# A change to a kernel

A Trainium2 kernel in Tile. Each change is traced through the code before it is run; then its result is given, and at the end why.

## The reference

~~~python
import numpy as np
import jax
import jax.numpy as jnp
def _softmax(x, axis=-1):
    return jax.nn.softmax(x, axis=axis)
def _gelu(x):
    return jax.nn.gelu(x, approximate=True)
def _silu(x):
    return jax.nn.silu(x)
def _sigmoid(x):
    return jax.nn.sigmoid(x)
def _layernorm(x, axis=-1, eps=1e-05):
    m = jnp.mean(x, axis=axis, keepdims=True)
    v = jnp.var(x, axis=axis, keepdims=True)
    return (x - m) / jnp.sqrt(v + eps)
def _scatter_add(tgt, idx, src, axis=0):
    return tgt.at[idx].add(src)
def _segment_sum(src, seg, n):
    return jax.ops.segment_sum(src, seg, n)
kernel_name = 'mk_gnn_resnorm_d2_gnn_r8_8b49ae'
def setup_inputs(seed: int=0):
    np.random.seed(seed)
    _w = jnp.asarray
    def _rec_inputs():
        import jax
        import jax.numpy as jnp
        _gk = jax.random.key(seed)
        x = -0.000202 + 1 * jax.random.normal(jax.random.fold_in(_gk, 1), (12500, 64), jnp.float32)
        src = jax.random.randint(jax.random.fold_in(_gk, 2), (400000,), 0, 12500, jnp.int32)
        dst = jnp.minimum((12500 * jax.random.uniform(jax.random.fold_in(_gk, 3), (400000,)) ** 2.0).astype(jnp.int32), 99999)
        _o = jnp.argsort(dst, stable=True)
        src = src[_o]
        dst = dst[_o]
        edge_attr_32 = -8.62073e-06 + 0.999901 * jax.random.normal(jax.random.fold_in(_gk, 11), (400000, 32), jnp.float32)
        return (x, src, dst, edge_attr_32)
    x, src, dst, edge_attr_32 = _rec_inputs()
    def _L0_gnn_setup():
        import jax, jax.numpy as jnp
        import numpy as np
        N_NODES = 12500
        N_EDGES = 125000
        NODE_DIM = 64
        EDGE_DIM = 32
        EPS = 1e-05
        SLOPE = 0.1
        def _mlp2(v, W1, b1, W2, b2):
            h = jax.nn.leaky_relu(v @ W1 + b1, negative_slope=SLOPE)
            return h @ W2 + b2
        key = jax.random.key(seed)
        ks = jax.random.split(key, 8)
        s = 0.05
        return {'x': jax.random.normal(ks[0], (N_NODES, NODE_DIM), dtype=jnp.float32), 'edge_attr': jax.random.normal(ks[1], (N_EDGES, EDGE_DIM), dtype=jnp.float32), 'W1n': jax.random.normal(ks[2], (NODE_DIM, 2 * NODE_DIM), dtype=jnp.float32) * s, 'b1n': jnp.zeros((2 * NODE_DIM,), dtype=jnp.float32), 'W2n': jax.random.normal(ks[3], (2 * NODE_DIM, NODE_DIM), dtype=jnp.float32) * s, 'b2n': jnp.zeros((NODE_DIM,), dtype=jnp.float32), 'W1e': jax.random.normal(ks[4], (EDGE_DIM, NODE_DIM), dtype=jnp.float32) * s, 'b1e': jnp.zeros((NODE_DIM,), dtype=jnp.float32), 'W2e': jax.random.normal(ks[5], (NODE_DIM, NODE_DIM), dtype=jnp.float32) * s, 'b2e': jnp.zeros((NODE_DIM,), dtype=jnp.float32), 'res_w': jnp.ones((1,), dtype=jnp.float32), 'dp_scale': jnp.ones((1,), dtype=jnp.float32), 'gamma': jnp.ones((NODE_DIM,), dtype=jnp.float32), 'beta': jnp.zeros((NODE_DIM,), dtype=jnp.float32), 'edge_index': jax.random.randint(ks[6], (2, N_EDGES), 0, N_NODES, dtype=jnp.int64) if jax.config.jax_enable_x64 else jax.random.randint(ks[6], (2, N_EDGES), 0, N_NODES, dtype=jnp.int32)}
    _L0_gnn_all = _L0_gnn_setup()
    _L0_gnn_in = {k: v for k, v in _L0_gnn_all.items() if k in ('W1n', 'b1n', 'W2n', 'b2n', 'W1e', 'b1e', 'W2e', 'b2e', 'res_w', 'dp_scale', 'gamma', 'beta')}
    del _L0_gnn_all
    def _L1_gnn_setup():
        import jax, jax.numpy as jnp
        import numpy as np
        N = 8192
        E = 131072
        K = 2
        key = jax.random.key(seed)
        k1, k2, k3, k4 = jax.random.split(key, 4)
        x = jax.random.normal(k1, (N, 64), dtype=jnp.float32)
        edge_index = jax.random.randint(k2, (2, E), 0, N, dtype=jnp.int64)
        W = jax.random.normal(k3, (64, 64), dtype=jnp.float32) * (1.0 / np.sqrt(64))
        b = jax.random.normal(k4, (64,), dtype=jnp.float32) * 0.01
        return {'x': x, 'edge_index': edge_index, 'W': W, 'b': b}
    _L1_gnn_all = _L1_gnn_setup()
    _L1_gnn_in = {k: v for k, v in _L1_gnn_all.items() if k in ('W', 'b')}
    del _L1_gnn_all
    return {'x': x, 'src': src, 'dst': dst, 'edge_attr_32': edge_attr_32, 'L0_gnn_W1n': _L0_gnn_in['W1n'], 'L0_gnn_b1n': _L0_gnn_in['b1n'], 'L0_gnn_W2n': _L0_gnn_in['W2n'], 'L0_gnn_b2n': _L0_gnn_in['b2n'], 'L0_gnn_W1e': _L0_gnn_in['W1e'], 'L0_gnn_b1e': _L0_gnn_in['b1e'], 'L0_gnn_W2e': _L0_gnn_in['W2e'], 'L0_gnn_b2e': _L0_gnn_in['b2e'], 'L0_gnn_res_w': _L0_gnn_in['res_w'], 'L0_gnn_dp_scale': _L0_gnn_in['dp_scale'], 'L0_gnn_gamma': _L0_gnn_in['gamma'], 'L0_gnn_beta': _L0_gnn_in['beta'], 'L1_gnn_W': _L1_gnn_in['W'], 'L1_gnn_b': _L1_gnn_in['b']}
def reference(x, src, dst, edge_attr_32, L0_gnn_W1n, L0_gnn_b1n, L0_gnn_W2n, L0_gnn_b2n, L0_gnn_W1e, L0_gnn_b1e, L0_gnn_W2e, L0_gnn_b2e, L0_gnn_res_w, L0_gnn_dp_scale, L0_gnn_gamma, L0_gnn_beta, L1_gnn_W, L1_gnn_b):
    import jax
    import jax.numpy as jnp
    def _L0_gnn_ref(x, edge_attr, W1n, b1n, W2n, b2n, W1e, b1e, W2e, b2e, res_w, dp_scale, gamma, beta, edge_index):
        import jax, jax.numpy as jnp
        import numpy as np
        N_NODES = 12500
        N_EDGES = 125000
        NODE_DIM = 64
        EDGE_DIM = 32
        EPS = 1e-05
        SLOPE = 0.1
        def _mlp2(v, W1, b1, W2, b2):
            h = jax.nn.leaky_relu(v @ W1 + b1, negative_slope=SLOPE)
            return h @ W2 + b2
        num_nodes = x.shape[0]
        x_t = _mlp2(x, W1n, b1n, W2n, b2n)
        e_t = _mlp2(edge_attr, W1e, b1e, W2e, b2e)
        src, dst = (edge_index[0], edge_index[1])
        msgs = x_t[src] * e_t * dp_scale
        aggregated = jax.ops.segment_sum(msgs, dst, num_segments=num_nodes)
        out = x + aggregated * res_w
        mu = jnp.mean(out, axis=-1, keepdims=True)
        var = jnp.mean(jnp.square(out - mu), axis=-1, keepdims=True)
        return (out - mu) * jax.lax.rsqrt(var + EPS) * gamma + beta
    def _L1_gnn_ref(x, edge_index, W, b):
        import jax, jax.numpy as jnp
        import numpy as np
        N = 8192
        E = 131072
        K = 2
        n = x.shape[0]
        loops = jnp.arange(n, dtype=edge_index.dtype)
        row = jnp.concatenate([edge_index[0], loops])
        col = jnp.concatenate([edge_index[1], loops])
        deg = jax.ops.segment_sum(jnp.ones_like(col, dtype=x.dtype), col, num_segments=n)
        deg_inv_sqrt = jnp.where(deg > 0, jax.lax.rsqrt(jnp.maximum(deg, 1e-12)), 0.0).astype(x.dtype)
        edge_weight = deg_inv_sqrt[row] * deg_inv_sqrt[col]
        h = x
        for _ in range(K):
            msgs = edge_weight[:, None] * h[col]
            h = jax.ops.segment_sum(msgs, row, num_segments=n)
        out = h @ W.T + b
        return out
    edge_index = jnp.stack([src, dst])
    x = _layernorm(x + _L0_gnn_ref(x, edge_attr_32, L0_gnn_W1n, L0_gnn_b1n, L0_gnn_W2n, L0_gnn_b2n, L0_gnn_W1e, L0_gnn_b1e, L0_gnn_W2e, L0_gnn_b2e, L0_gnn_res_w, L0_gnn_dp_scale, L0_gnn_gamma, L0_gnn_beta, edge_index), axis=-1)
    x = _layernorm(x + _L1_gnn_ref(x, edge_index, L1_gnn_W, L1_gnn_b), axis=-1)
    return x
_drawn_inputs = setup_inputs
def setup_inputs(seed=0):
    import zlib
    import numpy as np
    out = dict(_drawn_inputs(seed))
    spreads = {'L0_gnn_b1n': (0.0, 0.1),
     'L0_gnn_b2n': (0.0, 0.1),
     'L0_gnn_b1e': (0.0, 0.1),
     'L0_gnn_b2e': (0.0, 0.1),
     'L0_gnn_gamma': (1.0, 0.2),
     'L0_gnn_beta': (0.0, 0.1)}
    factors = {'L1_gnn_b': 4.86}
    for name, (base, spread) in spreads.items():
        noise = np.random.default_rng([zlib.crc32(name.encode()), seed]).standard_normal(out[name].shape)
        drawn = base * np.exp(spread * noise) if base else spread * noise
        out[name] = jnp.asarray(drawn.astype(out[name].dtype))
    for name, factor in factors.items():
        out[name] = (out[name] * factor).astype(out[name].dtype)
    return out
~~~

## The kernel

This version passes the check below. Parts that the changes do not touch are left out, as marked.

~~~python
import math
from contextlib import ExitStack
import numpy as np
import concourse.bass as bass
import concourse.tile as tile
from concourse import mybir
from concourse.bass import ds
from concourse.masks import make_identity
from concourse._compat import with_exitstack
F32 = mybir.dt.float32
BF16 = mybir.dt.bfloat16
FP8 = mybir.dt.float8e4
I16 = mybir.dt.int16
I32 = mybir.dt.int32
AF = mybir.ActivationFunctionType
ALU = mybir.AluOpType
AX = mybir.AxisListType
PSUM = bass.MemoryType.PSUM
P = 128
N = 12500
E = 400000
D = 64
ED = 32
H = 2 * D
EPS = 1e-5
SLOPE = 0.1
MAGIC = 12582912.0
SCC = 3
QC = 4 * SCC
NCH = E // P
NQ = -(-NCH // QC)
EPAD = NQ * QC * P
SEGQ = 16
NSEG = -(-NQ // SEGQ)
SEGC = SEGQ * QC
REL = 32
PAD_DST = 30000
NW = -(-N // P)
NPAD = NW * P
LASTK = N - (NW - 1) * P
RING = 7
LNW = 4
FA = 32
FB = 391
PITCH = FA * FB
NBLK = N // 4
Z = 5.5
ER = 128
NRUN = E // ER
NCAND = 36
EXT = 130
STG = 8
MAXDUP = 16
NBIG = 48
SC = 512
NSC = -(-PITCH // SC)
def _share(n):
    return math.sqrt(n / N)
def _plan_slots():
    cost = {1: 249, 2: 267, 4: 302}
    blocks = []
    for k in range(NBLK):
        best = None
        for w in (1, 2, 4):
            caps = []
            for g in range(4 // w):
                n = 4 * k + g * w
                p = _share(n + w) - _share(n)
                m = E * p
                caps.append(math.ceil((m + Z * math.sqrt(m * (1 - p))) / P))
            c = cost[w] * sum(caps)
            if best is None or c < best[0]:
                best = (c, w, caps)
        blocks.append(best)
    return blocks
def _plan_windows():
    res = []
    for q in range(NQ):
        lo_e, hi_e = q * QC * P, min((q + 1) * QC * P, E)
        def node(e, s):
            p = e / E
            p = min(max(p + s * 6.0 * math.sqrt(max(p * (1 - p), 0.0) / E), 0.0), 1.0)
            return min(N * p * p + s * 0.5, N - 1)
        res.append((int(max(node(lo_e, -1), 0) // P), int(node(hi_e, 1) // P)))
    return res
BLOCKS = _plan_slots()
QWIN = _plan_windows()
SGS = []
_hi = NW
for _n in (14, 14, 14, 14, 14, 12, 8, 4, 3, 1):
    SGS.append((_hi - _n, _hi))
# ... lines 92 to 98 stand in the diff
HT = 4
TROWS = NPAD + P
def _slot_tables():
    slots = []
    for k in range(NBLK - 1, -1, -1):
        _, w, caps = BLOCKS[k]
        for g in range(4 // w):
            for j in range(caps[g]):
                slots.append((k, w, g, j, j == caps[g] - 1))
    return slots
SLOTS = _slot_tables()
NSB = -(-len(SLOTS) // P)
SB4 = 4
NSBP = -(-NSB // SB4) * SB4
def _first_run(n):
    p = _share(n)
    e = E * p - 6.5 * math.sqrt(E * p * (1 - p)) - 2
    return min(max(int(e // ER), 0), NRUN - NCAND)
def slot_runs():
    r = np.zeros((NSBP * P,), np.int64)
    for i, (k, w, g, _, _) in enumerate(SLOTS):
        r[i] = _first_run(4 * k + g * w)
    return r.reshape(NSBP, P).T[:, :, None] + np.arange(NCAND)
def shape_tables():
    t = np.full((NSBP * P,), 20000.0, np.float32)
    j = np.zeros((NSBP * P,), np.float32)
    e = np.zeros((NSBP * P,), np.float32)
    for i, (k, w, g, jj, last) in enumerate(SLOTS):
        base = 4 * k + g * w
        t[i] = base
        j[i] = P * jj
        e[i] = base + w if last else 0.0
    tabs = [np.ascontiguousarray(v.reshape(NSBP, P).T) for v in (t, j, e)]
    first = slot_runs()[:, :, 0]
    used = tabs[0] < N
    tabs.append((first - 1).astype(np.float32))
    tabs.append(np.where(used & (first > 0), 0.5, -1.0).astype(np.float32))
    tabs.append(
        np.where(used & (first < NRUN - NCAND), NCAND - 0.5, NCAND + 1.0).astype(
            np.float32
        )
    )
    lo = np.array([[P * a for a, _ in QWIN]], np.float32)
    hi = np.array([[P * (b + 1) - 1 for _, b in QWIN]], np.float32)
    return tabs + [lo, hi]
@with_exitstack
def tile_fast(
    ctx: ExitStack,
    tc: tile.TileContext,
    flag: bass.AP,
    xpad: bass.AP,
    xT: bass.AP,
    srcs: bass.AP,
    dsts: bass.AP,
    dstn: bass.AP,
    base: bass.AP,
    base4: bass.AP,
    qlo: bass.AP,
    qhi: bass.AP,
    runs: bass.AP,
    cand: bass.AP,
    edges: bass.AP,
    slotT: bass.AP,
    slotJ: bass.AP,
    slotE: bass.AP,
    slotR: bass.AP,
    slotLo: bass.AP,
    slotHi: bass.AP,
    winlo: bass.AP,
    winhi: bass.AP,
    srcrow: bass.AP,
    ea: bass.AP,
    W1n: bass.AP,
    b1n: bass.AP,
    W2n: bass.AP,
    b2n: bass.AP,
    W1e: bass.AP,
    b1e: bass.AP,
    W2e: bass.AP,
    b2e: bass.AP,
# ... lines 179 to 186 left out
):
    nc = tc.nc
    xt_tab = tc.dram_tile([NPAD, D], F32, name="xt_tab")
    x1_tab = tc.dram_tile([P, NW, D], F32, name="x1_tab")
# ... lines 191 to 194 left out
    hop_tab = [tc.dram_tile([TROWS, D], F32, name=f"hop_tab{t}") for t in range(HT)]
# ... lines 196 to 198 left out
    keep = ctx.enter_context(tc.tile_pool(name="keep", bufs=1))
    gp = keep.tile([P, NW, 3, D], BF16, name="gp")
    hacc = keep.tile([P, NW, D], F32, name="hacc")
    dis = keep.tile([P, NW], F32, name="dis")
# ... lines 203 to 216 left out
    with tc.tile_pool(name="srch", bufs=2) as srch, tc.tile_pool(
        name="srch1", bufs=1
    ) as srch1, tc.tile_pool(name="ps0", bufs=4, space=PSUM) as ps0:
# ... lines 220 to 234 left out
        XC = 7 * P
# ... lines 236 to 249 left out
        with tc.high_priority():
            nc.vector.tensor_tensor(
                lt, cd, sT[:, :, None].to_broadcast([P, NSBP, NCAND]), op=ALU.is_lt
# ... lines 253 to 264 left out
        for c in range(0, NPAD // 2, XC):
            for h in range(2):
# ... lines 267 to 283 left out
                po = ps0.tile([P, XC // P, D], F32, name="po0")
                for i in range(XC // P):
                    nc.tensor.matmul(
                        po[:, i, :],
# ... lines 288 to 293 left out
                mlp_done = nc.vector.tensor_add(
                    xt, po, b2nt[:, None, :].to_broadcast([P, XC // P, D])
# ... lines 296 to 307 left out
        for k in range(0, NSBP, SB4):
            ks = slice(k, k + SB4)
            lt2 = srch.tile([P, SB4, ER], F32, name="lt2")
            nc.vector.tensor_tensor(
                lt2,
                run[:, ks, :],
                sT[:, ks, None].to_broadcast([P, SB4, ER]),
# ... lines 315 to 337 left out
        nc.vector.tensor_copy(iota_k, iota_f[:, :P, None].to_broadcast([P, P, KS]))
# ... lines 339 to 348 left out
        with tc.tile_pool(name="tmp0", bufs=1) as t0:
# ... lines 350 to 372 left out
        with tc.tile_pool(name="tmp1", bufs=1) as t1:
            r = t1.tile([1, D], F32, name="b2r")
            nc.sync.dma_start(r, b2e[None, :])
            for k in range(3):
# ... lines 377 to 383 left out
                nc.vector.tensor_copy(hw, h[:, None, :].to_broadcast([1, 2 * SCC, D]))
# ... lines 385 to 400 left out
        d2 = const.tile([P, NW], F32, name="d2")
# ... lines 402 to 428 left out
    lnp = main.enter_context(tc.tile_pool(name="lnp", bufs=1))
# ... lines 430 to 450 left out
    def load_seg(k):
# ... lines 452 to 460 left out
        nc.vector.tensor_tensor(
            rel.rearrange("p (s c) -> p s c", c=SCC),
            di.rearrange("p (s c) -> p s c", c=SCC),
            bs[:, :, None].to_broadcast([P, SEGQ * 4, SCC]),
# ... lines 465 to 534 left out
    def level1(q):
        def f():
# ... lines 537 to 539 left out
            nc.vector.tensor_tensor(
                oh,
                iota_f[:, None, :REL].to_broadcast([P, QC, REL]),
                rel[:, c0 : c0 + QC, None].to_broadcast([P, QC, REL]),
# ... lines 544 to 561 left out
    def level2(q):
        def f():
# ... lines 564 to 574 left out
            tot = tots.pop(q)
# ... lines 576 to 585 left out
    def layernorm(y, v, k):
# ... lines 587 to 589 left out
        nc.vector.tensor_sub(y, v, m[:, :k, None].to_broadcast([P, k, D]))
# ... lines 591 to 597 left out
        nc.vector.tensor_mul(y, y, r[:, :k, None].to_broadcast([P, k, D]))
# ... lines 599 to 605 left out
    def nodes(lo, hi):
        k = hi - lo
        ws = slice(lo, hi)
        acc = lnp.tile([P, LNW, D + 1], F32, name="accw", bufs=2)
        i = 0
        while i < k:
# ... lines 612 to 627 left out
        nc.vector.tensor_mul(y, y, gam[:, None, :].to_broadcast([P, k, D]))
        nc.vector.tensor_add(y, y, bet[:, None, :].to_broadcast([P, k, D]))
        nc.vector.tensor_add(y, y, xs)
        x1 = lnp.tile([P, LNW, D], F32, name="x1", bufs=2)[:, :k]
        layernorm(x1, y, k)
        deg = lnp.tile([P, LNW], F32, name="deg")
        nc.scalar.activation(deg[:, :k], acc[:, :, D], AF.Sqrt, bias=1.0)
        nc.vector.reciprocal(dis[:, ws], deg[:, :k])
        nc.vector.tensor_mul(d2[:, ws], dis[:, ws], dis[:, ws])
        g = lnp.tile([P, LNW, D], F32, name="lg")[:, :k]
        nc.vector.tensor_mul(g, x1, dis[:, ws, None].to_broadcast([P, k, D]))
        nc.vector.tensor_add(hacc[:, ws, :], hacc[:, ws, :], g)
        split3(g, ws, k)
        nc.vector.tensor_add(x1, x1, bb[:, None, :].to_broadcast([P, k, D]))
        nc.sync.dma_start(x1_tab[:, ws, :], x1)
# ... lines 643 to 655 left out
    def prepare(k4):
        ed = eds.pop(k4)
        src = ed[:, :, :P, 0]
        dst = ed[:, :, :P, 1]
        ks = slice(k4 * SB4, (k4 + 1) * SB4)
# ... lines 661 to 664 left out
        nc.vector.tensor_tensor(
            key, dst, sT[:, ks, None].to_broadcast([P, SB4, P]), op=ALU.subtract
# ... lines 667 to 693 left out
    def key_onehot(i):
        w = SLOTS[i][1]
        j0, n = i % P, 1
        while n < KS and i + n < len(SLOTS) and j0 + n < P and SLOTS[i + n][1] == w:
# ... lines 698 to 700 left out
        nc.vector.tensor_tensor(
            t[:, : w * FA, :n],
            iota_k[:, : w * FA, :n],
            keyT[:, None, j0 : j0 + n].to_broadcast([P, w * FA, n]),
# ... lines 705 to 713 left out
    def adjacency():
        i = 0
        stage = None
        for k in range(NBLK - 1, -1, -1):
# ... lines 718 to 726 left out
            for g in range(4 // w):
                rows = slice(g * w * FA, (g + 1) * w * FA)
                for j in range(caps[g]):
# ... lines 730 to 741 left out
                    nc.tensor.matmul(
                        pa[rows, :],
                        koh.pop(i),
# ... lines 745 to 747 left out
                        tile_position=(0, rows.start),
# ... lines 749 to 791 left out
    def scatter_start(pool, psum, psum1):
        tri = pool.tile([P, P, QC], BF16, name="tri")
        nc.vector.tensor_scalar(
            tri,
            iota_f[:, :P, None].to_broadcast([P, P, QC]),
# ... lines 797 to 820 left out
    def scatter_seg(k):
# ... lines 822 to 829 left out
        nc.vector.tensor_tensor(
            w.rearrange("p (s c) -> p s c", c=SCC),
            di.rearrange("p (s c) -> p s c", c=SCC),
            bs[:, :, None].to_broadcast([P, SEGQ * 4, SCC]),
# ... lines 834 to 836 left out
        nc.vector.tensor_tensor(
            key,
            w.rearrange("p (q c) -> p q c", c=QC),
            spc["kofs"][:, None, :].to_broadcast([P, SEGQ, QC]),
# ... lines 841 to 850 left out
        nc.vector.scalar_tensor_tensor(row, si, float(NW), w, op0=ALU.mult, op1=ALU.add)
        spc["segs"][k] = [t.rearrange("p (q c) -> p q c", c=QC) for t in (sn, row)]
        spc["segs"][k].append(key)
    def scatter_prep(q, ct, first):
# ... lines 855 to 863 left out
        nc.vector.tensor_tensor(
            sel, row, sn[:, None, :].to_broadcast([P, P, QC]), op=ALU.is_equal
# ... lines 866 to 877 left out
        nc.vector.tensor_tensor(
            oh,
            iota_k[:, :, :QC],
            key[:, None, :].to_broadcast([P, P, QC]),
# ... lines 882 to 896 left out
    def load_adj(pool, sg, c):
        lo, hi = SGS[sg]
        w = min(SC, PITCH - c * SC)
        t = pool.tile([P, SGMAX, SC], FP8, name="at")
        full = (min(hi * P, N) - lo * P) // P
        nc.sync.dma_start(
            t[:, :full, :w],
            adj[sg][: full * P, c * SC : c * SC + w].rearrange("(w p) s -> p w s", p=P),
        )
        if full < hi - lo:
            nc.sync.dma_start(
                t[:LASTK, full, :w], adj[sg][full * P :, c * SC : c * SC + w]
            )
        return t
    def hop_mms(acc, t, lo, hi, c, first):
        w = min(SC, PITCH - c * SC)
        mms = []
        n = hi - lo
        def hm(i, start):
            kk = LASTK if lo + i == NW - 1 else P
# ... lines 917 to 924 left out
        def lw(i):
            kk = LASTK if lo + i == NW - 1 else P
# ... lines 927 to 944 left out
    def hop1():
        pend = []
        for sg in range(len(SGS)):
            while not (
# ... lines 949 to 955 left out
            for c in range(NSC):
                if c + 2 < NSC:
                    tiles[c + 2] = load_adj(hopp, sg, c + 2)
                acc = psH.tile([P, SC], F32, name="hacc_p")
                w = min(SC, PITCH - c * SC)
                for f in hop_mms(acc, tiles.pop(c), *SGS[sg], c, True):
                    f()
                    yield 240
                ev = hevp.tile([P, SC], F32, name="hev")
                nc.scalar.copy(ev[:, :w], acc[:, :w])
                pend.append((ev, c, w))
                if len(pend) > 1:
                    combine(*pend.pop(0))
                    yield 700
        while pend:
            combine(*pend.pop(0))
            yield 700
        half = SGMAX * SC
        ts = []
        for c in range(0, PITCH, half):
            w = min(half, PITCH - c)
            t = hopp.tile([P, half], FP8, name="at")
            nc.sync.dma_start(t[:, :w], adj[sg][:, c : c + w])
            ts.append(t)
        yield 0
        while ln_done[0] > 0:
            yield None
        GB = SC // D
        late = [j for j in range(0, NW, GB) if j + GB > W0]
        for j0 in late + list(range(0, late[0], GB)):
            n = min(GB, NW - j0)
            if j0 // GB % 2:
# ... lines 988 to 991 left out
            for j in range(j0, j0 + n):
                t, c = ts[j * P // half], j * P % half
                m = min(P, PITCH - j * P)
                for k in range(3):
                    nc.tensor.matmul(
                        pc[:m, j - j0, :],
# ... lines 998 to 1003 left out
            nc.vector.tensor_add(
                hacc[:, j0 : j0 + full, :], hacc[:, j0 : j0 + full, :], pc[:, :full, :]
            )
            if full < n:
                nc.vector.tensor_add(
                    hacc[:m, NW - 1, :], hacc[:m, NW - 1, :], pc[:m, full, :]
                )
            yield 1000
    def combine(ev, c, w):
        pc = psC.tile([P, SC // P, D], F32, name="pc")
# ... lines 1014 to 1018 left out
        j0 = c * SC // P
        full = w // P
        nc.vector.tensor_add(
            hacc[:, j0 : j0 + full, :], hacc[:, j0 : j0 + full, :], pc[:, :full, :]
        )
        if w % P:
            m = w % P
            nc.vector.tensor_add(
                hacc[:m, j0 + full, :], hacc[:m, j0 + full, :], pc[:m, full, :]
            )
    order = list(range(NQ - 1, -1, -1))
    ln_done = [NW]
    a_gen = adjacency()
    h_gen = hop1()
    a_total = sum(bk[0] + 20 for bk in BLOCKS)
# ... lines 1034 to 1042 left out
    def zero_table(i):
        assert ln_done[0] > NW // 2 and not a_done
        j0, j1 = (0, NW // 2) if i % 2 == 0 else (NW // 2, NW)
        tab = hop_tab[i // 2]
        nc.sync.dma_start(
            tab[:NPAD].rearrange("(p j) d -> p j d", j=NW)[:, j0:j1, :],
            hacc[:, : j1 - j0, :],
# ... lines 1050 to 1058 left out
    groups = [(h - LNW, h) for h in range(NW, LNW, -LNW)]
# ... lines 1060 to 1067 left out
    sparse = list(range(NQ - 1, Q0 - 1, -1))
    for t in range(NQ + 3):
# ... lines 1070 to 1080 left out
        if 0 <= t - ZERO < 2 * HT:
# ... lines 1082 to 1087 left out
        for f in units:
# ... lines 1089 to 1091 left out
            while a_live and a_spent < a_goal:
# ... lines 1093 to 1098 left out
            while h_live and h_budget > 0:
# ... lines 1100 to 1108 left out
        if a_spent >= a_total:
            if not spc:
                counts.close()
                scatter_start(
                    main.enter_context(tc.tile_pool(name="spp", bufs=1)),
# ... lines 1114 to 1122 left out
        if q_done is not None:
            top = QWIN[q_done - 1][1] if q_done > 0 else -1
            while groups and groups[0][0] > top:
                lo, hi = groups.pop(0)
# ... lines 1127 to 1129 left out
    assert next(a_gen, None) is None
    with tc.high_priority(PRIO):
        for c in h_gen:
            assert c is not None
    assert not groups
# ... lines 1135 to 1137 left out
    nc.vector.tensor_scalar(
        g4, qn[:, Q0:], 1.0 - P * W0, 0.0, op0=ALU.add, op1=ALU.max
# ... lines 1140 to 1146 left out
    if dbg is not None:
        nc.sync.dma_start(dbg["hacc"], hacc)
        nc.sync.dma_start(dbg["dis"], dis)
# ... lines 1150 to 1152 left out
    h2 = ctx.enter_context(tc.tile_pool(name="h2", bufs=2))
    h2k = ctx.enter_context(tc.tile_pool(name="h2k", bufs=1))
# ... lines 1155 to 1159 left out
    dense = [(lo, min(lo + DW, W0)) for lo in range(0, W0, DW)]
    def load_dense(lo, hi, c):
        t = h2a.tile([P, DW, SC], FP8, name="at2")
        w = min(SC, PITCH - c * SC)
        for sg, (a, z) in enumerate(SGS):
            a0, z0 = max(a, lo), min(z, hi)
            if a0 < z0:
                nc.sync.dma_start(
                    t[:, a0 - lo : z0 - lo, :w],
                    adj[sg][
                        (a0 - a) * P : (z0 - a) * P, c * SC : c * SC + w
# ... lines 1171 to 1177 left out
    def sp_load(q):
        ct = h2.tile([P, QC, P], FP8, name="ct2", bufs=4)
# ... lines 1180 to 1187 left out
    def sp_add(q):
        g = h2.tile([P, 3, D], BF16, name="g4t", bufs=3)
# ... lines 1190 to 1194 left out
        )
        ct = cts.pop(q)
        tot = h2.tile([P, QC, D], F32, name="tot2", bufs=3)
        real = min(QC, NCH - q * QC)
        for u in range(0, real, 6):
            n = min(6, real - u)
            pt = psT.tile([P, 6, D], F32, name="pt2")
            for i in range(n):
                for k in range(3):
                    nc.tensor.matmul(
                        pt[:, i, :],
                        ct[:, u + i, :],
                        g[:, k, :],
                        start=(k == 0),
                        stop=(k == 2),
                    )
            nc.scalar.copy(tot[:, u : u + n, :], pt[:, :n, :])
        for i in range(real):
            nc.gpsimd.indirect_dma_start(
                out=hop_tab[(q * QC + i) % HT],
                out_offset=bass.IndirectOffsetOnAxis(ap=first[:, q - Q0, i : i + 1], axis=0),
                in_=tot[:, i, :],
                in_offset=None,
                compute_op=ALU.add,
            )
    SPRE = 3
    GW = 8
    G2 = 4
    GWB = 2
    gwf = h2k.tile([P, NW - W0, D], F32, name="gwf")
    def scaled(lo, hi):
        g = h2.tile([P, GW, D], F32, name="g2", bufs=G2)[:, : hi - lo]
        nc.vector.tensor_mul(
            g,
            hacc[:, lo:hi, :],
            d2[:, lo:hi, None].to_broadcast([P, hi - lo, D]),
        )
        return g
    def product(lo, hi):
        k = hi - lo
        g = scaled(lo, hi)
        gw = gwf[:, lo - W0 : hi - W0]
        for i in range(0, k, 2):
            n = min(2, k - i)
            pt = psC.tile([P, P], F32, name="pc2")
            nc.tensor.transpose(
                pt[: n * D], g[:, i : i + n, :].rearrange("p w d -> p (w d)"), ident
            )
            gt = h2.tile([P, P], F32, name="gt")
            nc.scalar.copy(gt[: n * D], pt[: n * D])
            pw = psT.tile([P, 2, D], F32, name="pt2")
            nc.tensor.matmul(
                pw[:, :n], gt[: n * D], wtd[: n * D, :n], start=True, stop=True
            )
            nc.scalar.copy(gw[:, i : i + n, :], pw[:, :n])
        parts = h2.tile([P, GW, 3, D], BF16, name="gwp", bufs=GWB)
        r = g
        nc.scalar.copy(parts[:, :k, 0, :], gw)
        nc.vector.tensor_sub(r, gw, parts[:, :k, 0, :])
        nc.scalar.copy(parts[:, :k, 1, :], r)
        nc.vector.tensor_sub(r, r, parts[:, :k, 1, :])
        nc.scalar.copy(parts[:, :k, 2, :], r)
        r0 = 1 + (lo - W0) * P
        nc.sync.dma_start(
            gw_tab[r0 : r0 + k * P].rearrange("(w p) d -> p w d", p=P),
            parts[:, :k].rearrange("p w t d -> p w (t d)"),
        )
    tiles = {}
    for c in range(1):
        tiles[c] = [load_dense(*d, c) for d in dense]
    for q in sparse[:SPRE]:
        sp_load(q)
    prods = [(max(W0, hi - GW), hi) for hi in range(NW, W0, -GW)]
    splits = [(lo, min(lo + GW, W0)) for lo in range(0, W0, GW)]
    ORDER = "spppsspssssssss"
    for o in ORDER:
        if o == "p" and prods:
            product(*prods.pop(0))
        elif o == "s" and splits:
            lo, hi = splits.pop(0)
# ... lines 1275 to 1335 stand in the diff
            nc.scalar.activation(vv, yy, AF.Square)
            nc.vector.tensor_reduce(mm, vv, AX.X, ALU.add)
            nc.scalar.activation(mm, mm, AF.Sqrt, bias=eps_c[:rows], scale=1.0 / D)
            nc.vector.reciprocal(mm, mm)
            nc.vector.tensor_mul(yy, yy, mm[:, :, None].to_broadcast([rows, k, D]))
            if rows < P:
                nc.sync.dma_start(out[a * P : a * P + rows, :], yy[:, 0, :])
            else:
                nc.sync.dma_start(
                    out[a * P : z * P, :].rearrange("(w p) d -> p w d", p=P), yy
                )
    sp = list(sparse)
# ... lines 1348 to 1354 stand in the diff
    for c in range(NSC):
        if c + 1 < NSC:
            tiles[c + 1] = [load_dense(*d, c + 1) for d in dense]
        w = min(SC, PITCH - c * SC)
        acc = ps2.tile([P, SC], F32, name="acc2")
        ts = tiles.pop(c)
        for t, (lo, hi) in zip(ts, dense):
            for f in hop_mms(acc, t, lo, hi, c, lo == 0):
                f()
            credit += RATE / len(dense)
            while credit > 0 and sp_done < len(sp):
                credit -= 1
                with tc.high_priority(PRIO2):
                    if sp_next < len(sp):
                        sp_load(sp[sp_next])
# ... lines 1370 to 1375 stand in the diff
            wi = wi0 + j
            nc.tensor.matmul(
                acc[:, j * P : j * P + m],
                gp[:, wi, 0:2, :].rearrange("p t d -> p (t d)"),
                identb[:, :m],
                start=False,
                stop=False,
                skip_group_check=True,
            )
        for j in range(max(0, min(-(-w // P), W0 - wi0))):
            m = min(P, w - j * P)
            h = j % 2
            nc.tensor.matmul(
                acc[D * h : D * (h + 1), j * P : j * P + m],
                gp[:, wi0 + j, 2, :],
                identb[:, :m],
                start=False,
                stop=False,
                skip_group_check=True,
                tile_position=(0, D * h),
# ... lines 1396 to 1408 stand in the diff
    pf = ps3.tile([1, 1], F32, name="po")
    nc.tensor.matmul(pf, top, ones_f, start=True, stop=True)
    ff = h2.tile([1, 1], F32, name="ff", bufs=1)
    nc.vector.tensor_scalar(ff, pf, 0.5, None, op0=ALU.is_gt)
    nc.vector.tensor_copy(flag, ff)
NP = 125
NJ = 100
NROWS = P * NJ
C = 25
S = 5
G = 5
CE = C * P
IT = E // (S * CE)
NT = 4
JB = 20
@with_exitstack
def tile_general(
    ctx: ExitStack,
    tc: tile.TileContext,
    x: bass.AP,
    xT: bass.AP,
    src: bass.AP,
    dst: bass.AP,
    src_c: bass.AP,
    dst_c: bass.AP,
    ea: bass.AP,
    W1n: bass.AP,
    b1n: bass.AP,
    W2n: bass.AP,
    b2n: bass.AP,
    W1e: bass.AP,
    b1e: bass.AP,
    W2e: bass.AP,
    b2e: bass.AP,
    res_w: bass.AP,
    dp_scale: bass.AP,
    gamma: bass.AP,
    beta: bass.AP,
    WT: bass.AP,
    b: bass.AP,
    out: bass.AP,
):
    nc = tc.nc
    xt_tab = tc.dram_tile([N, D], F32, name="gen_xt_tab")
    g_tab = [tc.dram_tile([N, D], F32, name=f"g_tab{h}") for h in range(2)]
    msg_acc = [tc.dram_tile([NROWS, D + 1], F32, name=f"msg_acc{t}") for t in range(NT)]
    hop_acc = [
        [tc.dram_tile([NROWS, D], F32, name=f"hop_acc{h}_{t}") for t in range(NT)]
        for h in range(2)
    ]
    src_first = tc.dram_tile([IT, P, S * C], I32, name="src_first")
    def slots(tab, np_=NP):
        return tab.rearrange("(p j) d -> p j d", j=NJ)[:np_]
    consts = ctx.enter_context(tc.tile_pool(name="consts", bufs=1))
    ident = consts.tile([P, P], F32, name="ident")
    make_identity(nc, ident)
    tri = consts.tile([P, P], F32, name="tri")
    nc.gpsimd.memset(tri, 1.0)
    nc.gpsimd.affine_select(
        out=tri,
        in_=tri,
        pattern=[[-1, P]],
        compare_op=ALU.is_gt,
        fill=0.0,
        base=0,
        channel_multiplier=1,
    )
    spare = consts.tile([P, 1], F32, name="spare")
    nc.gpsimd.iota(
        spare,
        pattern=[[0, 1]],
        base=N,
        channel_multiplier=1,
        allow_small_or_imprecise_dtypes=True,
    )
    ones_row = consts.tile([1, P], F32, name="ones_row")
    nc.gpsimd.memset(ones_row, 1.0)
    with tc.tile_pool(name="zeros", bufs=1) as zpool:
        zeros = zpool.tile([P, NJ * (D + 1)], F32, name="zeros")
        nc.vector.memset(zeros, 0.0)
# ... lines 1489 to 1498 left out
    with tc.tile_pool(name="nw", bufs=1) as nw, tc.tile_pool(
        name="nwork", bufs=2
    ) as nwork, tc.tile_pool(name="nps", bufs=2, space=PSUM) as nps:
# ... lines 1502 to 1508 left out
        nc.sync.dma_start(b2, b2n[None, None, :].to_broadcast([1, G, D]))
        for blk in range(NJ // JB):
# ... lines 1511 to 1526 left out
            for k in range(JB // G):
                po = nps.tile([NP, G, D], F32, name="pon")
                nc.tensor.matmul(po, ones_row[:, :NP], b2, start=True, stop=False)
                for i in range(G):
                    nc.tensor.matmul(
                        po[:, i, :],
# ... lines 1533 to 1537 left out
                nc.vector.tensor_copy(xt[:, k * G : (k + 1) * G, :], po)
            nc.sync.dma_start(slots(xt_tab)[:, blk * JB : (blk + 1) * JB, :], xt)
    def selection(pool, idx_row, idx_f, s):
# ... lines 1541 to 1545 left out
        nc.vector.tensor_tensor(
            sel,
            row,
            idx_f[:, s * C : (s + 1) * C, None].to_broadcast([P, C, P]),
# ... lines 1550 to 1552 left out
    def firsts(pool, sel, idx_f, first, s):
        cols = slice(s * C, (s + 1) * C)
        low = pool.tile([P, C, P], F32, name="low", bufs=1)
        nc.vector.tensor_mul(low, sel, tri[:, None, :].to_broadcast([P, C, P]))
# ... lines 1557 to 1578 left out
    with tc.tile_pool(name="ew", bufs=1) as ew, tc.tile_pool(
        name="eidx", bufs=1
    ) as eidx, tc.tile_pool(name="ework", bufs=2) as ework, tc.tile_pool(
        name="eps", bufs=2, space=PSUM
    ) as eps:
# ... lines 1584 to 1592 left out
        with tc.For_i(0, IT) as it:
# ... lines 1594 to 1600 left out
            for s in range(S):
# ... lines 1602 to 1630 left out
                for g in range(C // G):
# ... lines 1632 to 1641 left out
                    cg = slice(g * G, (g + 1) * G)
# ... lines 1643 to 1657 left out
    keep = ctx.enter_context(tc.tile_pool(name="keep", bufs=1))
    x1 = keep.tile([NP, NJ, D], F32, name="x1")
    gs = keep.tile([NP, NJ, D], F32, name="gs")
    dis = keep.tile([NP, NJ], F32, name="dis")
    eps_c = keep.tile([NP, 1], F32, name="eps_c")
    nc.vector.memset(eps_c, EPS)
    def wide(v):
        return v[:, :, None].to_broadcast([NP, JB, D])
# ... lines 1666 to 1676 left out
    def accumulated(pool, tabs, js, width):
        parts = []
        for t in range(NT):
            a = pool.tile([NP, JB, width], F32, name=f"acc{t}")
            nc.sync.dma_start(a, slots(tabs[t])[:, js, :])
            parts.append(a)
        while len(parts) > 1:
# ... lines 1684 to 1687 left out
    blocks = [slice(k * JB, (k + 1) * JB) for k in range(NJ // JB)]
    with tc.tile_pool(name="n1w", bufs=1) as n1w, tc.tile_pool(
        name="n1", bufs=2
    ) as n1:
# ... lines 1692 to 1700 left out
        for js in blocks:
            xs = n1.tile([NP, JB, D], F32, name="xs")
            nc.sync.dma_start(xs, x[:, js, :])
            acc = accumulated(n1, msg_acc, js, D + 1)
# ... lines 1705 to 1710 left out
            nc.vector.tensor_mul(y, y, gam[:, None, :].to_broadcast([NP, JB, D]))
            nc.vector.tensor_add(y, y, bet[:, None, :].to_broadcast([NP, JB, D]))
            nc.vector.tensor_add(y, y, xs)
            layernorm(n1, x1[:, js, :], y)
            deg = n1.tile([NP, JB], F32, name="deg")
            nc.scalar.activation(deg, acc[:, :, D], AF.Sqrt, bias=1.0)
            nc.vector.reciprocal(dis[:, js], deg)
            nc.vector.tensor_mul(gs[:, js, :], x1[:, js, :], wide(dis[:, js]))
            nc.sync.dma_start(slots(g_tab[0])[:, js, :], gs[:, js, :])
    for h in range(2):
        with tc.tile_pool(name=f"hidx{h}", bufs=1) as hidx, tc.tile_pool(
            name=f"hwork{h}", bufs=2
        ) as hwork, tc.tile_pool(name=f"hps{h}", bufs=4, space=PSUM) as hps:
# ... lines 1724 to 1764 left out
        if h == 0:
            with tc.tile_pool(name="n2", bufs=2) as n2:
                for js in blocks:
                    acc = accumulated(n2, hop_acc[0], js, D)
                    nc.vector.tensor_add(acc, acc, gs[:, js, :])
                    nc.vector.tensor_mul(acc, acc, wide(dis[:, js]))
                    nc.vector.tensor_mul(gs[:, js, :], acc, wide(dis[:, js]))
                    nc.sync.dma_start(slots(g_tab[1])[:, js, :], gs[:, js, :])
    with tc.tile_pool(name="n3w", bufs=1) as n3w, tc.tile_pool(
        name="n3", bufs=2
    ) as n3, tc.tile_pool(name="n3p", bufs=2, space=PSUM) as n3p:
# ... lines 1776 to 1781 left out
        nc.vector.tensor_add(x1b, x1, bb[:, None, :].to_broadcast([NP, NJ, D]))
        for js in blocks:
            acc = accumulated(n3, hop_acc[1], js, D)
            nc.vector.tensor_add(acc, acc, gs[:, js, :])
            nc.vector.tensor_mul(acc, acc, wide(dis[:, js]))
            v = n3.tile([NP, JB, D], F32, name="v")
            for q in range(JB // 4):
# ... lines 1789 to 1798 left out
                for r in range(2):
                    po = n3p.tile([NP, 2, D], F32, name=f"po{r}")
                    rows = slice(r * D, (r + 1) * D)
                    for i in range(2):
                        nc.tensor.matmul(
                            po[:, i, :], hT[rows, i, :], wt[rows, :], start=True, stop=True
                        )
                    vs = v[:, 4 * q + r : 4 * q + 4 : 2, :]
                    xq = js.start + 4 * q
                    nc.vector.tensor_add(vs, po, x1b[:, xq + r : xq + 4 : 2, :])
            y = n3.tile([NP, JB, D], F32, name="y")
            layernorm(n3, y, v)
            nc.sync.dma_start(out[:, js, :], y)
# ... lines 1812 to 1890 left out
def in_order(tc):
# ... lines 1892 to 1895 left out
    for ins in list(tc.nc.cur_bb.bb.instructions):
# ... lines 1897 to 1933 left out
~~~

## The check

Each version is built for the chip and then run in the instruction-level simulator with its race detector on. The run must end, and the outputs must be finite and agree with the reference within bounds. A version can fail by a data race, a semaphore race, a deadlock, NaN or inf, wrong values, a read of memory that it has not written, or a refusal by the build. The simulator fills memory that was never written with NaN and refuses most reads of bytes that still belong to an earlier tile. Tile gives a tile its slot at its first write; tiles of one tag take their slots in the order in which the code first writes them, while other ready work may be reordered; a deadlock over slots is found when the kernel is built.

## Change 1, to the kernel above

~~~diff
--- before.py
+++ after.py
@@ -92,7 +92,7 @@
     _hi -= _n
 assert _hi == 0
 SGMAX = max(b - a for a, b in SGS)
-W0 = 73
+W0 = 74
 Q0 = min(q for q in range(NQ) if QWIN[q][1] >= W0)
 SROWS = (NW - W0) * P
 DW = 14
@@ -1275,61 +1275,66 @@
             last_split = split3(scaled(lo, hi), slice(lo, hi), hi - lo)
     assert not prods and not splits
     vs = hacc
+    FB_ = 8
     def rows_of(j0, n):
         full = min(n, NW - 1 - j0)
         parts = [(P, j0, j0 + full)] if full else []
         if full < n:
             parts.append((LASTK, NW - 1, NW))
         return parts
+    def begin(j0, n):
+        z = j0 + n
+        nc.sync.dma_start(vs[:, j0:z, :], x1_tab[:, j0:z, :])
+        i = max(j0, W0)
+        if i < z:
+            g = gwf[:, i - W0 : z - W0]
+            nc.vector.tensor_mul(
+                g, g, dis[:, i:z, None].to_broadcast([P, z - i, D])
+            )
+            nc.vector.tensor_add(vs[:, i:z], vs[:, i:z], g)
     def partial(ev, c, w):
         n = -(-w // P)
         j0 = c * SC // P
-        x1 = h2.tile([P, SC // P, D], F32, name="x1l")[:, :n]
-        nc.sync.dma_start(x1, x1_tab[:, j0 : j0 + n, :])
         po = ps3.tile([P, SC // P, D], F32, name="po")
         for j in range(n):
             m = min(P, w - j * P)
             nc.tensor.matmul(
                 po[:m, j, :], ev[:, j * P : j * P + m], wt2, start=True, stop=True
             )
+        t = h2.tile([P, SC // P, D], F32, name="pot")
         for rows, a, z in rows_of(j0, n):
-            nc.vector.tensor_copy(vs[:rows, a:z], po[:rows, a - j0 : z - j0])
-            i = max(a, W0)
-            if i < z:
-                nc.vector.tensor_add(
-                    vs[:rows, i:z], vs[:rows, i:z], gwf[:rows, i - W0 : z - W0]
-                )
+            js = slice(a - j0, z - j0)
             nc.vector.tensor_mul(
-                vs[:rows, a:z],
-                vs[:rows, a:z],
+                t[:rows, js],
+                po[:rows, js],
                 dis[:rows, a:z, None].to_broadcast([rows, z - a, D]),
             )
-            nc.vector.tensor_add(vs[:rows, a:z], vs[:rows, a:z], x1[:rows, a - j0 : z - j0])
-    def finish(j0, n):
-        FB_ = 8
+            nc.vector.tensor_add(vs[:rows, a:z], vs[:rows, a:z], t[:rows, js])
+    def scattered(j0, n):
         ts = []
         for t in range(HT):
-            a = h2.tile([P, FB_, D], F32, name=f"ht{t}", bufs=1)
+            a = h2.tile([P, FB_, D], F32, name=f"ht{t}", bufs=1)[:, :n]
             nc.sync.dma_start(
-                a[:, :n],
+                a,
                 hop_tab[t][:NPAD].rearrange("(p w) d -> p w d", w=NW)[:, j0 : j0 + n, :],
             )
             ts.append(a)
+        for i in range(1, HT, 2):
+            nc.gpsimd.tensor_add(ts[i - 1], ts[i - 1], ts[i])
+        for i in range(2, HT, 2):
+            nc.vector.tensor_add(ts[0], ts[0], ts[i])
+        js = slice(j0, j0 + n)
+        nc.vector.tensor_mul(
+            ts[0], ts[0], dis[:, js, None].to_broadcast([P, n, D])
+        )
+        nc.vector.tensor_add(vs[:, js], vs[:, js], ts[0])
+    def norm(j0, n):
         y = h2.tile([P, FB_, D], F32, name="y2", bufs=1)
         m = h2.tile([P, FB_], F32, name="m2")
         for rows, a, z in rows_of(j0, n):
             k = z - a
             js = slice(a - j0, z - j0)
-            q = [t[:rows, js] for t in ts]
-            for i in range(1, HT, 2):
-                nc.gpsimd.tensor_add(q[i - 1], q[i - 1], q[i])
-            for i in range(2, HT, 2):
-                nc.vector.tensor_add(q[0], q[0], q[i])
             vv, yy, mm = vs[:rows, a:z], y[:rows, js], m[:rows, js]
-            nc.vector.tensor_mul(
-                q[0], q[0], dis[:rows, a:z, None].to_broadcast([rows, k, D])
-            )
-            nc.vector.tensor_add(vv, vv, q[0])
             nc.vector.tensor_reduce(mm, vv, AX.X, ALU.add)
             nc.vector.tensor_scalar(mm, mm, 1.0 / D, None, op0=ALU.mult)
             nc.vector.tensor_sub(yy, vv, mm[:, :, None].to_broadcast([rows, k, D]))
@@ -1348,7 +1353,8 @@
     sp_next = SPRE
     sp_done = 0
     PRIO2 = 400
-    FINISH = [(j, min(8, NW - j)) for j in range(0, NW, 8)]
+    blocks = [(j, min(FB_, NW - j)) for j in range(0, NW, FB_)]
+    to_begin, to_scatter, to_norm = list(blocks), list(blocks), list(blocks)
     RATE = 1.7
     credit = 1.5
     pend = None
@@ -1370,6 +1376,8 @@
                         sp_next += 1
                     sp_add(sp[sp_done])
                     sp_done += 1
+            if sp_done == len(sp) and to_scatter:
+                scattered(*to_scatter.pop(0))
         wi0 = c * SC // P
         for j in range(max(0, min(-(-w // P), W0 - wi0))):
             m = min(P, w - j * P)
@@ -1396,13 +1404,24 @@
             )
         ev = h2.tile([P, SC], F32, name="ev2")
         nc.scalar.copy(ev[:, :w], acc[:, :w])
+        while to_begin and to_begin[0][0] < (c + 1) * SC // P:
+            begin(*to_begin.pop(0))
         if pend:
             partial(*pend)
+            done = pend[1] * SC // P + SC // P
+            while (
+                to_norm
+                and sum(to_norm[0]) <= done
+                and len(to_norm) > len(to_scatter)
+            ):
+                norm(*to_norm.pop(0))
         pend = (ev, c, w)
+    assert sp_done == len(sp) and not to_begin
+    while to_scatter:
+        scattered(*to_scatter.pop(0))
     partial(*pend)
-    assert sp_done == len(sp)
-    for j0, n in FINISH:
-        finish(j0, n)
+    for j0, n in to_norm:
+        norm(j0, n)
     top = h2.tile([P, 1], F32, name="ctop", bufs=1)
     nc.vector.tensor_reduce(top, chk, AX.X, ALU.max)
     nc.vector.tensor_scalar(top, top, 0.5, None, op0=ALU.is_gt)
~~~

### Trace

1. The diff, in order.
 - `W0` goes from 73 to 74. It moves `Q0`, `SROWS`, `gwf`, `dense`, `prods` and `splits`.
 - `FB_` moves out of `finish`.
 - `begin` is new. It DMAs `x1_tab` into `vs` (which is `hacc`) and adds `gwf * dis`, scaled in place.
 - `partial` drops tag `x1l`, takes tag `pot`, and now accumulates into `vs`.
 - `finish` splits into `scattered` (reads `hop_tab`, tags `ht0..3`, adds into `vs`) and `norm` (tags `y2`, `m2`).
 - Three lists `to_begin`, `to_scatter`, `to_norm` replace `FINISH`.
 - `scattered` is called inside the `for t` loop, `begin` after the `ev2` copy, and `norm` after `partial`. The leftovers run at the end.

2. Constants.
 - `NW` = 98, `LASTK` = 12500 - 97*128 = 84, `PITCH` = 12512, `NSC` = 25.
 - `NCH` = 3125, `NQ` = 261.
 - `dense` runs 0,14,28,42,56,70, so there are 6 entries, the last being (70,74).
 - `prods` is (90,98), (82,90), (74,82), which covers 74..97 exactly.
 - `splits` has 10 entries.
 - `ORDER` holds 4 p and 11 s. The guards `and prods` and `and splits` skip the surplus, so the assertion `not prods and not splits` holds.

3. Q0 under W0 = 74.
 - For q = 224, hi_e = 345600 and p = 0.864. With six sigma p is about 0.86725, and N*p*p is about 9402, which is window 73.
 - For q = 225, hi_e = 347136 and p = 0.86784, rising to 0.87105. That gives about 9484, which is window 74.
 - So `Q0` = 225, and `sparse` runs 260 down to 225, which is 36 entries.

4. Are the operands of `begin` written?
 - `x1_tab[:, ws, :]` is stored from `x1` on all 128 partitions, and the old `partial` read the same full height.
 - `gwf` columns 0..23 are filled by `scalar.copy(gw[...], pw[:, :n])` on all partitions.
 - `dis[:, ws]` is also written at full height.
 - For block (72,8), i = 74, so `gwf[:, 0:6]` meets `vs[:, 74:80]`, and the shapes agree.
 - The in-place scaling comes after the `parts` copies, and no later reader of `gwf` is printed. This closes.

5. Does `begin` destroy `hacc` while it is still needed?
 - `scaled` is the printed reader in this phase, and every call to it stands before the c loop. Tile tracks that read before the DMA write. This closes.

6. `partial`.
 - `t[:rows, js]` takes `po[:rows, js]` and `dis`: one PSUM input, one SBUF input, an SBUF output in float32. The second add has SBUF operands only.
 - Rows 84..127 of window 97 are neither written in `t` nor read.
 - Tag `pot` costs 4*64*4 = 1024 bytes per buffer, the same as `x1l`. `gwf` loses 256 bytes. Space does not grow.

7. `ht` tags have one buffer each. `scattered` reads them and finishes before the next call's writes. The release hangs on the call's own adds and multiply, not on anything later, so no slot cycle appears. The GpSimd adds touch SBUF only.

8. Now the order of `begin` and `scattered` on the same block.
 - `begin` overwrites: `nc.sync.dma_start(vs[:, j0:z, :], x1_tab[:, j0:z, :])`.
 - `scattered` adds: `nc.vector.tensor_add(vs[:, js], vs[:, js], ts[0])`.
 - For each block `begin` therefore has to come first in the code. Does it? Nothing in the guard `if sp_done == len(sp) and to_scatter:` looks at `to_begin`.

9. When does `sp_done` reach 36?
 - Credit starts at 1.5 and gains 1.7/6 = 0.2833 per t. The loop `while credit > 0` takes one each time, so the count equals the ceiling of the accumulated credit.
 - First trip, c = 0, t = 0: 1.783, so two are done.
 - After c = 18: 1.5 + 19*1.7 = 33.8, so 34 are done.
 - At c = 19: 34.083, 34.367, 34.65, 34.933, 35.217 for t = 0..4.
 - The 36th comes at c = 19, t = 4, and the same trip calls `scattered` on block 0.

10. Schedule of `scattered`, one block per t, over 13 blocks.
 - c = 19: blocks 0 and 1.
 - c = 20: blocks 2..7.
 - c = 21: block 8 at t = 0, block 9 at t = 1, block 10 at t = 2, block 11 at t = 3, block 12 at t = 4.

11. Schedule of `begin`, at the end of trip c, under `to_begin[0][0] < (c + 1) * SC // P`, that is j0 < 4(c+1).
 - c = 0: block 0.
 - c = 18: j0 < 76, so blocks 0..9 have begun.
 - c = 20: j0 < 84 adds block 10 (j0 = 80).
 - c = 21: j0 < 88 adds nothing, since block 11 has j0 = 88.
 - c = 22: 88 < 92, so block 11 begins.
 - c = 24: 96 < 100, so block 12 begins.

12. Comparison.
 - Blocks 0..10 begin before their scatter.
 - Block 11 is scattered at c = 21 and begun at c = 22. Block 12 is scattered at c = 21 and begun at c = 24.
 - For windows 88..97 the scattered sum is added to the old `hacc` content, then the x1 DMA writes over it. Tile keeps that write-after-write order as coded, so there is no race. The contribution is simply lost.
 - A one-off error in the count of 36 would not rescue it: with 37, the scatter starts at c = 20, t = 1 and reaches block 11 at c = 22, t = 0, still before that trip's `begin`.

13. Does anything restore the loss?
 - `to_scatter` has already been popped, so the tail `while to_scatter` does nothing.
 - `norm` is gated by `len(to_norm) > len(to_scatter)` and reads `vs` as it stands.
 - The asserts `sp_done == len(sp) and not to_begin` hold, so the build raises nothing.

14. Size of the error.
 - Rows 11264..12499 lose their edges whose dst lies in windows 74 and up. About 13 percent of edges are of that kind, so roughly 4 of 32 per row.
 - With `dis` near 0.25 and first-hop values near 0.25, the missing term is around 0.03 rms per element, with peaks near 0.1, against outputs of order 1.
 - The values stay finite. The check's bounds are not printed, but the three-way bfloat16 splits suggest float32-like agreement is sought.

15. Weighing. Legality, space, written bytes and slots close on the printed lines. The lost scatter in windows 88..97 is certain on every schedule, because it is fixed in the emitted order. The forecast is finite but wrong values in about a tenth of the output rows. The remaining doubt is how loose the bounds are.

Verdict before the run: it gives wrong values (chance of passing: 7 in 100).

### Result

The version gave wrong values.

~~~text
output 0 (12500, 64): relative error 2.387e-02 (under 2e-2 is asked for); farthest at (12244, 55): 0.9524539113044739 for 0.43659600615501404
~~~

## Trying a fix

Step 12 found it. Row 12244 of the message lies in window 95, hence in block 11, whose scattered sum the later `begin` overwrites; 2.387e-02 against 2e-2 is that loss. A repair has to keep each block's `scattered` behind its `begin`; this one does it in the guard that ignores `to_begin`.

~~~diff
--- before.py
+++ after.py
@@ -1377,5 +1377,5 @@
                     sp_add(sp[sp_done])
                     sp_done += 1
-            if sp_done == len(sp) and to_scatter:
+            if sp_done == len(sp) and len(to_scatter) > len(to_begin):
                 scattered(*to_scatter.pop(0))
         wi0 = c * SC // P
~~~

Both lists pop in block order, so the longer `to_scatter` proves that its head block has begun. Blocks 0 to 10 keep their places, block 11 moves to c = 23, t = 0, and block 12 to the tail loop, before its `norm`. No tile or byte is added, and the `norm` gate already waits for the scatter. The remaining risk is a smaller numerical error from a left-out use of `W0`, hidden under this one; that seems slight. Chance of passing: 93 in 100.

The patched version passed the check.

The run confirms that tying each scatter to its begin removes the error; the patched version was not run on a chip. The patch changes only where two calls are emitted: `scattered` for block 11 moves to c = 23, and for block 12 to the tail, outside the dense loop. The tail already follows every `begin`, so nothing else printed needs mending.

## Why change 1 failed

The deciding rule is from the code: a plain write after an add discards it. `begin` writes `vs` by DMA and `scattered` only adds, so an initialise and an accumulate on the same bytes do not commute.

Before the change, `partial` wrote `vs` with `tensor_copy`, and every `finish` came after the last `partial`, so nothing overwrote the sum. Tile keeps the emitted order of same-memory writes, so a chip would lose the same terms (not run).

The trace in hindsight. Steps 8 to 12 decided it, and their counts recompute.

Step 14's "peaks near 0.1" is false: the message's farthest element differs by 0.516. Its "around 0.03 rms" looks low too: if the relative error is a ratio of norms, 0.03 in about a tenth of the rows would give near 0.01 over the whole output. Its suggestion that "float32-like agreement is sought" did not hold either: the bound is 2e-2, missed narrowly, and the suggestion was a guess, since no bound was printed.

The failing run settles step 15's doubt about how loose the bounds are. The patched version's pass agrees with steps 4 to 7, which found no other fault in the lines it keeps. Step 5's closing on the printed readers alone was not contradicted.

To carry over. When one overwrite-then-add step is split into separately scheduled initialise and accumulate lists, run both schedules to the last block and check that each block's overwrite is emitted before its first add. A lost term is a fault whatever its size; the size and the check's bound decide only whether the check reports it.
